# A change to a kernel

A Trainium2 kernel in raw Bass. Each change is traced through the code before it is run; then its result is given, and at the end why.

## The inputs

From the reference program:

~~~python
kernel_name = 'mk_macaron_d1_jaxref_r4_3ccc56'
~~~

The reference program's inputs, by name, type and shape:

~~~text
L0_attn_x: float32 [8, 512, 256]
L0_attn_wq_w: float32 [256, 256]
L0_attn_wk_w: float32 [256, 256]
L0_attn_wv_w: float32 [256, 256]
L0_attn_q_norm_w: float32 [256]
L0_attn_k_norm_w: float32 [256]
L0_attn_alpha_w: float32 [1, 16384]
L0_attn_theta_w: float32 [1, 16384]
L0_attn_eta_w: float32 [1, 16384]
L0_attn_mem_w0: float32 [512, 256]
L0_attn_mem_w1: float32 [256, 512]
L0_attn_mem_ln_w: float32 [256]
L0_ffn_router_w: float32 [256, 8]
L0_ffn_router_b: float32 [8]
L0_ffn_sw1: float32 [256, 512]
L0_ffn_sb1: float32 [512]
L0_ffn_sw2: float32 [512, 256]
L0_ffn_sb2: float32 [256]
L0_ffn_rw1: float32 [8, 256, 512]
L0_ffn_rb1: float32 [8, 512]
L0_ffn_rw2: float32 [8, 512, 256]
L0_ffn_rb2: float32 [8, 256]
~~~

## The kernel

This version passes the check below. Parts that the changes do not touch are left out, as marked.

~~~python
# ... lines 1 to 5 stand in the diff
NM = S // CH
NT = B * CH // 128
TOK = NT * 128
I = 512
E = 8
NU = E + 1
DC, IC = D // 128, I // 128
WE = DC * I + IC * D
MEMW = IC * D + DC * I + D
# ... lines 15 to 31 stand in the diff
        self.sem, self.per = sem, per
    def at(self, occurrence, k=None):
        return occurrence * self.per + (self.per if k is None else k)
def macaron_kernel(nc, x_in, w_experts, w_attn, mem_in, consts_in, out):
    F, H = mybir.dt.float32, mybir.dt.float16
# ... lines 37 to 39 left out
    with ctx:
        def sb(name, shape, dt=F):
            return ctx.enter_context(nc.sbuf_tensor(name, shape, dt))
        def ev(name, per=1):
            return Event(ctx.enter_context(nc.semaphore(name)), per)
# ... lines 45 to 50 left out
        cst = sb("cst", [128, NC_COLS])
# ... lines 52 to 57 left out
        mem = sb("mem", [128, MEMW])
        sur = sb("sur", [128, MEMW])
        w1n = sb("w1n", [128, DC, I])
        reg_a = sb("reg_a", [128, MEMW])
        reg_b = sb("reg_b", [128, WE])
        reg_c = sb("reg_c", [128, NT, D])
        reg_d = sb("reg_d", [128, NT, D])
        reg_e = sb("reg_e", [128, NT * D])
        reg_f = sb("reg_f", [128, DC, TOK])
        kn = sb("kn", [128, NT, D])
        kv = sb("kv", [128, NT, D])
        hp = sb("hp", [128, NT, I])
        d2 = sb("d2", [128, NT, I])
# ... lines 71 to 73 left out
        lg = sb("lg", [128, 10, NT, E])
# ... lines 75 to 79 left out
        ones = cst[:, C_ONE:C_ONE + 128]
        aw = cst[:, C_AW:C_AW + 3 * D].rearrange("p (g d) -> p g d", g=3)
        knb, qnb = cst[:, C_KN:C_KN + D], cst[:, C_QN:C_QN + D]
# ... lines 83 to 101 stand in the diff
        mem_ln = mem[:, IC * D + DC * I:MEMW]
        at_sm = [0]
        def col(n):
# ... lines 105 to 115 stand in the diff
        waited = [col(1) for _ in range(5)]
        def bank(name):
            return ctx.enter_context(nc.psum_tensor(name, [128, 512], F))
# ... lines 119 to 130 stand in the diff
        ones_col = ev("shared_weight_set")
        mm1_ps = ev("hidden_in_psum", IC)
# ... lines 133 to 143 left out
        ln_lo = [ev(f"{n}_lnT_lo", DC) for n in nm]
        lg_ps, lg_v = ev("logits_in_psum"), ev("router_steps", 19)
        ex_ok = ev("router_exp")
        wt_ps, wt_ok = ev("weightsT_in_psum"), ev("weightsT_copied")
        b_ps, b_ok = ev("bias_in_psum", 2), ev("bias_added", 2)
        g_v, g_ps, g_th, g_ok = ev("gate_dots", 3), ev("gates_in_psum"), ev("gate_tanh", 2), ev("gates", 2)
# ... lines 150 to 160 stand in the diff
        bw, dy_ok = ev("backward_steps", 6), ev("dy_done", NT)
        dln_ps, dln_ok = ev("dln_in_psum"), ev("dln_copied")
        dyt_ps, dyt_ok = ev("dyT_in_psum", DC), ev("dyT_copied", DC)
        dh_ps, dz_ok = ev("dh_in_psum", NT), ev("dz_done", NT)
        dw_ps, dw_ok, dw_sq = ev("dW_in_psum", 4), ev("dW_copied", 4), ev("grad_squares", 2)
# ... lines 166 to 171 stand in the diff
        @block.sync
        def _(sp_eng):
            eng = sp_eng
            def load_x(M, src):
                eng.dma_start(xt[:, M % 2, :, :].rearrange("p j d -> p (j d)"), src)\
                   .then_inc(x_ld.sem, 16)
# ... lines 178 to 183 stand in the diff
                eng.wait_ge(w_lo.sem, w_lo.at(k - 2))
                if k < NU:
                    eng.dma_start(stage[k % 2], w_experts[:, k, :]).then_inc(stage_ld[k % 2].sem, 16)
                else:
                    eng.dma_start(stage[k % 2][:, 0:3 * DC * D], w_attn).then_inc(stage_ld[k % 2].sem, 16)
# ... lines 189 to 207 left out
            eng.wait_ge(x_st.sem, x_st.at(2 * NM - 1))
        @block.gpsimd
        def _(pool):
            pool.memset(neg_half, -0.5).then_inc(pool_c.sem, 1)
# ... lines 212 to 217 stand in the diff
                pool.tensor_tensor(var_eps[n], mv[:, n, :, 1], ln_eps, ALU.add)\
                    .then_inc(ln_ve[n].sem, 1)
                pool.wait_ge(ln_ve[n].sem, ln_ve[n].at(occ))
                pool.tensor_tensor(rstd[n], var_eps[n], neg_half, ALU.pow).then_inc(ln_rs[n].sem, 1)
            def rms_inv(ms, ms_eps, r, have, mid, done, occ):
                pool.wait_ge(have.sem, have.at(occ))
                pool.tensor_tensor(ms_eps, ms, rms_eps, ALU.add).then_inc(mid.sem, 1)
                pool.wait_ge(mid.sem, mid.at(occ))
                pool.tensor_tensor(r, ms_eps, neg_half, ALU.pow).then_inc(done.sem, 1)
            def k_rms(a):
# ... lines 228 to 242 stand in the diff
                ln_rstd(1, a)
                k_rms(a)
                y_rms(a)
            ln_rstd(0, 0)
            ln_rstd(0, 1)
# ... lines 248 to 255 stand in the diff
                ln_rstd(0, M + 1)
        @block.tensor
        def _(pe):
            def products(out_ap, pairs):
                for n, (lhs, rhs) in enumerate(pairs):
                    last = pe.matmul(out_ap, lhs, rhs, start=(n == 0), stop=(n == len(pairs) - 1))
                return last
            def guard(*waits):
                for event, value in waits:
                    pe.wait_ge(event.sem, value)
# ... lines 266 to 276 left out
            def mm2(M, e):
                u = NU * M + e
                pe.wait_ge(hid_lo.sem, hid_lo.at(u))
                for b in range(2):
                    if not (isinstance(M, int) and M == 0 and e == 0):
                        pe.wait_ge(acc_ok.sem, acc_ok.at(u - 1, b + 1))
                    for j in (2 * b, 2 * b + 1):
# ... lines 284 to 289 left out
                        last = products(ps_y[b][:, (j % 2) * D:(j % 2 + 1) * D], pairs)
                    last.then_inc(mm2_ps.sem, 1)
            def transposes(src, banks, done, occ_wait, *guards):
                guard(occ_wait, *guards)
                for c, ps in enumerate(banks):
                    for j in range(NT):
# ... lines 296 to 302 stand in the diff
                for j in range(NT):
                    t = slice(j * 128, (j + 1) * 128)
                    pairs = []
# ... lines 306 to 309 left out
                    last = products(ps_s[2][:, j * E:(j + 1) * E], pairs)
                last.then_inc(lg_ps.sem, 1)
            def weights_t(M):
                guard((lg_v, lg_v.at(M)))
                for j in range(NT):
                    last = pe.transpose(ps_s[3][0:NU, j * 128:(j + 1) * 128], wgt[:, j, :], ident)
                last.then_inc(wt_ps.sem, 1)
# ... lines 317 to 323 left out
            def gates(a, *guards):
                guard((g_v, g_v.at(a)), *guards)
                pe.matmul(ps_s[2][:, 0:NT], blk, gate_in[:, 0:NT], start=True, stop=True)
                pe.matmul(ps_s[2][:, NT:NT + 2], ones, gate_in[:, NT:NT + 2], start=True, stop=True)\
                  .then_inc(g_ps.sem, 1)
# ... lines 329 to 338 left out
            def project_kv(a, *guards):
                project(a, 0, 2 * D, lambda j: ps_s[j][:, :], *guards)
            def project_q(a, *guards):
                project(a, 2 * DC * D, D, lambda j: ps_s[j // 2][:, (j % 2) * D:(j % 2 + 1) * D], *guards)
            def k_t(a, *guards):
                transposes(kn, ps_s[2:4], kt_ps, (k_ok, k_ok.at(a)), *guards)
            def z(a, *guards):
# ... lines 346 to 353 stand in the diff
                guard((ht_ok, ht_ok.at(a)))
# ... lines 355 to 367 stand in the diff
                    t = slice(j * 128, (j + 1) * 128)
                    products(ps_s[j][:, :], [(dyt[:, c, t], w1n[:, c, :]) for c in range(DC)])\
                        .then_inc(dh_ps.sem, 1)
            def dw(a):
                guard((dz_ok, dz_ok.at(a)))
                for b in range(2):
                    for c in (2 * b, 2 * b + 1):
                        last = products(ps_s[b][:, (c % 2) * D:(c % 2 + 1) * D],
# ... lines 376 to 380 left out
                        .then_inc(dw_ps.sem, 1)
            def w1_natural(a, *guards):
# ... lines 383 to 389 stand in the diff
                guard((ln_lo[0], ln_lo[0].at(M)))
# ... lines 391 to 393 left out
                for e in range(NU):
# ... lines 395 to 401 left out
                    for step in fill.get(2 * e + 1, ()):
                        step()
# ... lines 404 to 429 stand in the diff
            guard((rw_l, rw_l.at(0)))
            router(0)
# ... lines 432 to 434 left out
            with pe.Fori(1, NM - 1) as M:
                experts(M, scan_fill(M - 1, M))
# ... lines 437 to 464 stand in the diff
                act.wait_ge(stage_ld[k % 2].sem, stage_ld[k % 2].at(k // 2))
                if k < NU:
                    copy(we_hi[:, k, :], stage[k % 2], SW).then_inc(w_hi.sem, 1)
                else:
                    copy(wa_hi[:, :], stage[k % 2][:, 0:3 * DC * D], SW).then_inc(w_hi.sem, 1)
# ... lines 470 to 487 left out
            def ln_high(n, occ):
                dst, banks = (fx_hi[:, occ % 2, :, :], ps_s[2:4]) if n == 0 else (ax_hi, ps_s[0:2])
                for c in range(DC):
                    act.wait_ge(ln_tp[n].sem, ln_tp[n].at(occ, c + 1))
                    copy(dst[:, c, :], banks[c][:, :], SX).then_inc(ln_hi[n].sem, 1)
            def router_exp(M):
                act.wait_ge(lg_v.sem, lg_v.at(M, 3))
                act.activation(lg[:, 2, :, :], lg[:, 1, :, :], ACT.Exp).then_inc(ex_ok.sem, 1)
            def weights_t(M):
                act.wait_ge(wt_ps.sem, wt_ps.at(M))
                copy(d2[0:NU, 0, :], ps_s[3][0:NU, :]).then_inc(wt_ok.sem, 1)
            def gates(a):
                act.wait_ge(g_ps.sem, g_ps.at(a))
# ... lines 501 to 510 stand in the diff
                    act.wait_ge(p_sq.sem, p_sq.at(a, j))
# ... lines 512 to 546 stand in the diff
                for j in range(NT):
                    copy(pr[:, j, :], pr[:, j, :], y_r[:, j:j + 1]).then_inc(dy_ok.sem, 1)
            def dyt_copy(a):
                act.wait_ge(dln_ps.sem, dln_ps.at(a))
                copy(grad[:, IC * D + DC * I:MEMW], ps_s[0][:, 0:D]).then_inc(dln_ok.sem, 1)
                for c in range(DC):
                    act.wait_ge(dyt_ps.sem, dyt_ps.at(a, c + 1))
                    copy(dyt[:, c, :], ps_s[2 + c][:, :]).then_inc(dyt_ok.sem, 1)
# ... lines 555 to 561 stand in the diff
                act.wait_ge(dln_ok.sem, dln_ok.at(a))
                act.activation(junk, grad[:, IC * D + DC * I:MEMW], ACT.Square, accum_out=nrm[:, 1:2])\
                   .then_inc(dw_sq.sem, 1)
# ... lines 565 to 571 stand in the diff
                    if e < NU - 1:
# ... lines 573 to 577 left out
                    for step in fill.get(2 * e + 1, ()):
                        step()
# ... lines 580 to 599 stand in the diff
                        lambda: h_t(a, False), lambda: y(a), lambda: y_norm(a)]
            act.wait_ge(c_in.sem, c_in.at(0))
            copy(rw_hi[:, :], cst[:, C_RW:C_RW + DC * E], SW).then_inc(rw_h.sem, 1)
            ln_high(0, 0)
            split_weights(0)
            router_exp(0)
# ... lines 606 to 628 stand in the diff
        def _(dve):
            def low(dst, src, hi, scale):
                return dve.scalar_tensor_tensor(dst, src, scale, hi, ALU.mult, ALU.subtract)
            def over_d(c):
                return c.unsqueeze(2).to_broadcast([128, NT, D])
            def over_tiles(row, n=D):
                return row.unsqueeze(1).to_broadcast([128, NT, n])
# ... lines 636 to 646 left out
            def accumulate(M, e):
# ... lines 648 to 654 left out
                for b in range(2):
                    dve.wait_ge(mm2_ps.sem, mm2_ps.at(u, b + 1))
                    for j in (2 * b, 2 * b + 1):
                        w = wacc[:, M % 2, j, e:e + 1] if e < E else 0.5 / (SH * SW)
                        x = xt[:, M % 2, j, :]
                        last = dve.scalar_tensor_tensor(x, ps_y[b][:, (j % 2) * D:(j % 2 + 1) * D], w, x,
# ... lines 661 to 667 stand in the diff
                for j in range(NT):
                    dve.bn_stats(stats[:, n, j, :], xt[:, occ % 2, j, :]).then_inc(ln_st[n].sem, 1)
                dve.wait_ge(ln_st[n].sem, ln_st[n].at(occ))
# ... lines 671 to 674 left out
                for j in range(NT):
                    dve.tensor_scalar(dst[:, j, :], xt[:, occ % 2, j, :], mv[:, n, j, 0:1],
                                      rstd[n][:, j:j + 1], ALU.subtract, ALU.mult).then_inc(ln_xn[n].sem, 1)
            def ln_low(n, occ):
                f_lo, f_hi = fx_lo[:, occ % 2, :, :], fx_hi[:, occ % 2, :, :]
                dst, hi, banks = (f_lo, f_hi, ps_s[2:4]) if n == 0 else (ax_lo, ax_hi, ps_s[0:2])
# ... lines 681 to 688 stand in the diff
                    dve.wait_ge(lg_v.sem, lg_v.at(M, k[0]))
                def over_e(c):
# ... lines 691 to 699 stand in the diff
                step(dve.tensor_reduce(tot, lg[:, 2, :, :], AX.X, ALU.add))
# ... lines 701 to 722 left out
            def gate_dots(a):
                k = [0]
                def step(ins):
                    k[0] += 1
                    ins.then_inc(g_v.sem, 1)
                    dve.wait_ge(g_v.sem, g_v.at(a, k[0]))
# ... lines 729 to 731 left out
                for g in range(3):
                    dst = gate_in if g == 0 else gate_dot[:, g * NT:(g + 1) * NT]
                    for j in range(NT):
                        last = dve.tensor_tensor_reduce(out=products[g][:, j, :], in0=xna[:, j, :], in1=aw[:, g, :],
                                                        scale=1.0, scalar=0.0, op0=ALU.mult, op1=ALU.add,
                                                        accum_out=dst[:, j:j + 1])
# ... lines 738 to 740 left out
            def gates(a):
                dve.wait_ge(g_th.sem, g_th.at(a))
                dve.tensor_scalar(gate[:, :], gate_tanh[:, :], 0.5, 0.5, ALU.mult, ALU.add).then_inc(g_ok.sem, 1)
                dve.wait_ge(g_ok.sem, g_ok.at(a, 1))
# ... lines 745 to 753 stand in the diff
                for j in range(NT):
                    dve.scalar_tensor_tensor(kn[:, j, :], sp[:, j, 0:D], k_r[:, j:j + 1], weight,
                                             ALU.mult, ALU.mult).then_inc(k_ok.sem, 1)
            def project_kv(a):
                project(a, 2 * D, lambda j: ps_s[j][:, :], knb, True)
                dve.wait_ge(k_ok.sem, k_ok.at(a))
                dve.scalar_tensor_tensor(kv[:, :, :], sp[:, :, D:2 * D], -0.5 / (SX * SW), kn[:, :, :],
                                         ALU.mult, ALU.add).then_inc(kv_ok.sem, 1)
            def project_q(a):
                project(a, D, lambda j: ps_s[j // 2][:, (j % 2) * D:(j % 2 + 1) * D], qnb, False)
            def z(a):
                for j in range(NT):
# ... lines 766 to 777 stand in the diff
                def step(ins):
                    k[0] += 1
                    ins.then_inc(event.sem, 1)
                    dve.wait_ge(event.sem, event.at(occ, k[0]))
                return step
            def backward_pred(a):
# ... lines 784 to 811 left out
            def dz_step(a):
                for j in range(NT):
                    dve.wait_ge(dh_ps.sem, dh_ps.at(a, j + 1))
                    dve.scalar_tensor_tensor(dz[:, j, :], d2[:, j, :], 1.0, ps_s[j][:, :], ALU.add, ALU.mult)\
                       .then_inc(dz_ok.sem, 1)
            def norm_sum(a):
                dve.wait_ge(dw_sq.sem, dw_sq.at(a))
                dve.scalar_tensor_tensor(nrm_sum, nrm[:, 1:2], 1.0 / 128, nrm[:, 0:1], ALU.mult, ALU.add)\
                   .then_inc(n_v.sem, 1)
# ... lines 821 to 848 left out
            def attn_ln(a):
# ... lines 850 to 909 stand in the diff
    import numpy as np
    import concourse.bacc as bacc
    from concourse import mybir as mb
    from concourse.bass_utils import run_bass_kernel_spmd
    def get(name):
        return np.asarray(inputs["L0_" + name])
    def by_rows(w):
        return w.reshape(-1, 128, w.shape[1]).transpose(1, 0, 2).reshape(128, -1)
    def on_all(row):
        return np.broadcast_to(row.reshape(1, -1), (128, row.size))
# ... lines 920 to 926 left out
    mem = np.concatenate([by_rows(w1.T), by_rows(w0.T), on_all(get("attn_mem_ln_w"))], 1)
    f32 = x.dtype
    p = np.arange(128)
    b1 = np.concatenate([get("ffn_rb1"), get("ffn_sb1")[None]]).reshape(NU * IC, 128).T
    b2 = np.zeros((128, D), f32)
# ... lines 932 to 940 stand in the diff
    nc = bacc.Bacc("TRN2", target_bir_lowering=False, num_devices=1)
    args = {n: nc.dram_tensor(n, a.shape, mb.dt.from_np(a.dtype), kind="ExternalInput").ap()
# ... lines 943 to 947 left out
~~~

## The check

Each version is built for the chip and then run in the instruction-level simulator with its race detector on. The run must end, and the outputs must be finite and agree with the reference within bounds. A version can fail by a data race, a semaphore race, a deadlock, NaN or inf, wrong values, a read of memory that it has not written, or a refusal by the build. The simulator fills memory that was never written with NaN and refuses most reads of bytes that still belong to an earlier tile.

## Change 1, to the kernel above

~~~diff
--- before.py
+++ after.py
@@ -1,5 +1,5 @@
 import concourse.bass as bass
-from concourse import bass_isa, mybir
+from concourse import mybir
 from contextlib import ExitStack
 B, S, D = 8, 512, 256
 CH = 64
@@ -15,17 +15,21 @@
 SX = 64.0
 SW = 64.0
 SH = 16.0
+SK = 16.0
 LN_EPS, RMS_EPS = 1e-5, 1e-6
+H_SCALE = 0.5 * SH / (SK * SW)
 GRAD = 2.0 * 0.01 / (B * CH * D)
-C_ID, C_BLK, C_ONE = 0, 128, 256
-C_AW = 384
-C_KN = C_AW + 3 * D
-C_QN = C_KN + D
-C_B1 = C_QN + D
+C_ID = 0
+C_B1 = C_ID + 128
 C_RB = C_B1 + NU * IC
 C_REV = C_RB + E
 C_RW = C_REV + E
-C_B2 = C_RW + DC * E
+C_BLK = C_RW + DC * E
+C_ONE = C_BLK + 128
+C_AW = C_ONE + 128
+C_KN = C_AW + 3 * D
+C_QN = C_KN + D
+C_B2 = C_QN + D
 NC_COLS = C_B2 + D
 class Event:
     def __init__(self, sem, per):
@@ -83,19 +87,28 @@
         rb = cst[:, C_RB:C_RB + E]
         rev = cst[:, C_REV:C_REV + E]
         b2 = cst[0:NU, C_B2:C_B2 + D]
+        def parts(region, chunks, width):
+            both = region.bitcast(H)
+            n = chunks * width
+            return tuple(both[:, k * n:(k + 1) * n].rearrange("p (c w) -> p c w", c=chunks) for k in range(2))
         stage = [reg_a[:, 0:WE], reg_b[:, :]]
         tnh = reg_a[:, 0:NT * I].rearrange("p (j i) -> p j i", j=NT)
-        ht = reg_a[:, 0:IC * TOK].rearrange("p (c t) -> p c t", c=IC)
+        ht_hi, ht_lo = parts(reg_a[:, 0:IC * TOK], IC, TOK)
         grad = reg_a
         sp = reg_b[:, :].rearrange("p (j i) -> p j i", j=NT)
         dz = sp
         xna, yn = reg_c, reg_c
-        xnf, gy = reg_d, reg_d
-        half = reg_e[:, :].bitcast(H)
-        ax_hi = half[:, 0:DC * TOK].rearrange("p (c t) -> p c t", c=DC)
-        ax_lo = half[:, DC * TOK:2 * DC * TOK].rearrange("p (c t) -> p c t", c=DC)
+        gy = reg_d
+        reg_b4 = reg_b[:, 0:NT * D].rearrange("p (j d) -> p j d", j=NT)
+        def xnf(M):
+            return reg_d if isinstance(M, int) and M < 2 else reg_b4
+        ax_hi, ax_lo = parts(reg_e[:, :], DC, TOK)
         pr = reg_e[:, :].rearrange("p (j d) -> p j d", j=NT)
-        kt, dyt = reg_f, reg_f
+        kt_hi, kt_lo = parts(reg_f[:, :, :].rearrange("p c t -> p (c t)"), DC, TOK)
+        dyt = reg_f
+        w0_hi, w0_lo = parts(d2[:, 2:4, :].rearrange("p a i -> p (a i)"), DC, I)
+        w1_hi, w1_lo = parts(reg_d[:, :, :].rearrange("p j d -> p (j d)"), IC, D)
+        tnh_q = hp
         junk = reg_f[:, 0, 0:D]
         mem_w1t = mem[:, 0:IC * D].rearrange("p (c d) -> p c d", c=IC)
         mem_w0t = mem[:, IC * D:IC * D + DC * I].rearrange("p (c i) -> p c i", c=DC)
@@ -105,11 +118,11 @@
             at_sm[0] += n
             return sm[:, at_sm[0] - n:at_sm[0]]
         var_eps, rstd = [col(NT), col(NT)], [col(NT), col(NT)]
-        neg_half, pos_half, ln_eps, rms_eps = col(NT), col(1), col(NT), col(NT)
+        neg_half, pos_half, ln_eps, rms_eps, unscale = col(NT), col(1), col(NT), col(NT), col(NT)
         gate_dot = col(3 * NT)
         gate_in, gate_tanh, gate = col(NT + 2), col(NT + 2), col(NT + 2)
         k_ms, k_ms_eps, k_r = col(NT), col(NT), col(NT)
-        y_ms, y_ms_eps, y_r = col(NT), col(NT), col(NT)
+        y_ms, y_ms_eps, y_r, y_rs = col(NT), col(NT), col(NT), col(NT)
         dot, dot_neg = col(NT), col(NT)
         nrm, nrm_sum, nrm_all, nrm_root = col(2), col(1), col(1), col(1)
         nrm_c = [col(1) for _ in range(3)]
@@ -119,12 +132,12 @@
         ps_h = [bank(f"ps_h{i}") for i in range(2)]
         ps_y = [bank(f"ps_y{i}") for i in range(2)]
         ps_s = [bank(f"ps_s{i}") for i in range(4)]
-        c_in = ev("constants_loaded", 16)
+        c_in, c_rest = ev("constants_loaded", 16), ev("more_constants_loaded", 16)
         mem_ld = ev("memory_loaded", 16)
         stage_ld = [ev(f"stage{i}_loaded", 16) for i in range(2)]
         x_ld = ev("x_loaded", 16)
         x_st = ev("x_stored", 16)
-        pool_c = ev("pool_constants", 4)
+        pool_c = ev("pool_constants", 5)
         w_hi, w_lo = ev("weights_hi"), ev("weights_lo")
         rw_h, rw_l = ev("router_weights_hi"), ev("router_weights_lo")
         nscale = ev("norm_weights_scaled")
@@ -150,11 +163,11 @@
         p_ps, p_th, p_s = ev("proj_in_psum", NT), ev("proj_tanh", NT), ev("proj_silu", NT)
         p_sq, p_ve, p_r = ev("k_mean_square", NT), ev("k_ms_eps"), ev("k_rms_inv")
         k_ok, kv_ok = ev("k_done", NT), ev("k_minus_v")
-        kt_ps, kt_ok = ev("kT_in_psum", DC), ev("kT_copied", DC)
+        kt_ps, kt_h, kt_ok = ev("kT_in_psum", DC), ev("kT_hi", DC), ev("kT_lo", DC)
         z_ps, z_th, h_ok = ev("z_in_psum", NT), ev("z_tanh", NT), ev("hidden_mem", NT)
         d2_ok = ev("silu_derivative", 2)
-        ht_ps, ht_ok = ev("hT_in_psum", IC), ev("hT_copied", IC)
-        y_ps, y_sq, y_ve, y_ri = ev("y_in_psum", 2), ev("y_mean_square", NT), ev("y_ms_eps"), ev("y_rms_inv")
+        ht_ps, ht_h, ht_ok = ev("hT_in_psum", IC), ev("hT_hi", IC), ev("hT_lo", IC)
+        y_ps, y_sq, y_ve, y_ri = ev("y_in_psum", 2), ev("y_mean_square", NT), ev("y_ms_eps"), ev("y_rms_inv", 2)
         y_n = ev("y_normalised", NT)
         pred_v = ev("memory_out", 2)
         x_att = ev("attention_added")
@@ -166,6 +179,7 @@
         n_v, n_sum, n_rt = ev("norm_partial"), ev("norm_summed"), ev("norm_root")
         clip = ev("clip_steps", 4)
         sur_ok = ev("surprise_updated")
+        mem_hi, mem_lo = ev("memory_hi", 2), ev("memory_lo", 2)
         mem_ok = ev("memory_in_place")
         w1_ps, w1_ok = ev("w1_in_psum", DC), ev("w1_copied", DC)
         block = ctx.enter_context(nc.Block())
@@ -178,6 +192,8 @@
             eng.dma_start(xt[:, 0, :, :].rearrange("p j d -> p (j d)"), x_in[:, 0, :]).then_inc(x_ld.sem, 16)
             for k in range(2):
                 eng.dma_start(stage[k], w_experts[:, k, :]).then_inc(stage_ld[k].sem, 16)
+            eng.dma_start(cst[:, C_BLK:NC_COLS], consts_in[:, C_BLK:NC_COLS]).then_inc(c_rest.sem, 16)
+            eng.dma_start(mem[:, :], mem_in).then_inc(mem_ld.sem, 16)
             eng.wait_ge(x_ld.sem, x_ld.at(0))
             load_x(1, x_in[:, 1, :])
             for k in range(2, NU + 1):
@@ -212,6 +228,7 @@
             pool.memset(pos_half, 0.5).then_inc(pool_c.sem, 1)
             pool.memset(ln_eps, LN_EPS).then_inc(pool_c.sem, 1)
             pool.memset(rms_eps, RMS_EPS).then_inc(pool_c.sem, 1)
+            pool.memset(unscale, 1.0 / (SH * SW)).then_inc(pool_c.sem, 1)
             pool.wait_ge(pool_c.sem, pool_c.at(0))
             def ln_rstd(n, occ):
                 pool.wait_ge(ln_mv[n].sem, ln_mv[n].at(occ))
@@ -228,15 +245,19 @@
                 rms_inv(k_ms, k_ms_eps, k_r, p_sq, p_ve, p_r, a)
             def y_rms(a):
                 rms_inv(y_ms, y_ms_eps, y_r, y_sq, y_ve, y_ri, a)
-            def scan(a, next_tile=None):
+                pool.wait_ge(y_ri.sem, y_ri.at(a, 1))
+                pool.tensor_tensor(y_rs, y_r, unscale, ALU.mult).then_inc(y_ri.sem, 1)
+            def scan(a, next_tile=None, after_y=None):
                 ln_rstd(1, a)
                 k_rms(a)
                 if next_tile is not None:
                     ln_rstd(0, next_tile)
                 y_rms(a)
+                if after_y is not None:
+                    after_y()
                 pool.wait_ge(n_v.sem, n_v.at(a))
                 pool.tensor_tensor(waited[4], rms_eps[:, 0:1], rms_eps[:, 0:1], ALU.add)
-                pool.partition_all_reduce(nrm_all, nrm_sum, 128, bass_isa.ReduceOp.add).then_inc(n_sum.sem, 1)
+                pool.partition_all_reduce(nrm_all, nrm_sum, 128, bass.bass_isa.ReduceOp.add).then_inc(n_sum.sem, 1)
                 pool.wait_ge(n_sum.sem, n_sum.at(a))
                 pool.tensor_tensor(nrm_root, nrm_all, pos_half, ALU.pow).then_inc(n_rt.sem, 1)
             def apply(a):
@@ -248,8 +269,9 @@
             with pool.Fori(1, NM - 1) as M:
                 scan(M - 1, M + 1)
             scan(NM - 2)
-            scan(NM - 1)
-            apply(NM)
+            scan(NM - 1, after_y=lambda: ln_rstd(1, NM))
+            k_rms(NM)
+            y_rms(NM)
             ln_rstd(0, NM)
             with pool.Fori(NM, 2 * NM - 1) as M:
                 apply(M + 1)
@@ -296,7 +318,7 @@
                         last = pe.transpose(ps[:, j * 128:(j + 1) * 128], src[:, j, c * 128:(c + 1) * 128], ident)
                     last.then_inc(done.sem, 1)
             def ln_t(n, occ, *guards):
-                src, banks = (xnf, ps_s[2:4]) if n == 0 else (xna, ps_s[0:2])
+                src, banks = (xnf(occ), ps_s[2:4]) if n == 0 else (xna, ps_s[0:2])
                 transposes(src, banks, ln_tp[n], (ln_xn[n], ln_xn[n].at(occ)), *guards)
             def router(M, *guards):
                 guard((ln_lo[0], ln_lo[0].at(M)), *guards)
@@ -346,8 +368,11 @@
                 guard((kt_ok, kt_ok.at(a)), *guards)
                 for j in range(NT):
                     t = slice(j * 128, (j + 1) * 128)
-                    products(ps_s[j][:, :], [(kt[:, c, t], mem_w0t[:, c, :]) for c in range(DC)])\
-                        .then_inc(z_ps.sem, 1)
+                    pairs = []
+                    for c in range(DC):
+                        pairs += [(kt_hi[:, c, t], w0_hi[:, c, :]), (kt_hi[:, c, t], w0_lo[:, c, :]),
+                                  (kt_lo[:, c, t], w0_hi[:, c, :])]
+                    products(ps_s[j][:, :], pairs).then_inc(z_ps.sem, 1)
             def h_t(a, *guards):
                 transposes(hp, ps_s, ht_ps, (h_ok, h_ok.at(a)), *guards)
             def y(a):
@@ -355,13 +380,16 @@
                 for b in range(2):
                     for j in (2 * b, 2 * b + 1):
                         t = slice(j * 128, (j + 1) * 128)
-                        last = products(ps_s[b][:, (j % 2) * D:(j % 2 + 1) * D],
-                                        [(ht[:, c, t], mem_w1t[:, c, :]) for c in range(IC)])
+                        pairs = []
+                        for c in range(IC):
+                            pairs += [(ht_hi[:, c, t], w1_hi[:, c, :]), (ht_hi[:, c, t], w1_lo[:, c, :]),
+                                      (ht_lo[:, c, t], w1_hi[:, c, :])]
+                        last = products(ps_s[b][:, (j % 2) * D:(j % 2 + 1) * D], pairs)
                     last.then_inc(y_ps.sem, 1)
             def dln_dyt(a):
                 guard((dy_ok, dy_ok.at(a)))
                 products(ps_s[0][:, 0:D], [(ones, gy[:, j, :]) for j in range(NT)]).then_inc(dln_ps.sem, 1)
-                transposes(pr, ps_s[2:4], dyt_ps, (w1_ok, w1_ok.at(a)))
+                transposes(pr, ps_s[2:4], dyt_ps, (dy_ok, dy_ok.at(a)))
             def dh(a):
                 guard((dyt_ok, dyt_ok.at(a)), (dln_ok, dln_ok.at(a)))
                 for j in range(NT):
@@ -383,7 +411,7 @@
                 guard((mem_ok, mem_ok.at(a)), *guards)
                 for dc in range(DC):
                     for c in range(IC):
-                        last = pe.transpose(ps_s[2 + dc][:, c * 128:(c + 1) * 128],
+                        last = pe.transpose(ps_s[dc][:, c * 128:(c + 1) * 128],
                                             mem_w1t[:, c, dc * 128:(dc + 1) * 128], ident)
                     last.then_inc(w1_ps.sem, 1)
             def experts(M, fill, first=False):
@@ -404,26 +432,25 @@
             def scan_fill(a, M, more=True):
                 fill = {
                     2: [lambda: ln_t(1, a), lambda: weights_t(M)],
-                    3: [lambda: gates(a)],
-                    4: [lambda: project_kv(a, (g_th, g_th.at(a)), (wt_ok, wt_ok.at(M)))],
-                    5: [lambda: biases(M, (p_s, p_s.at(a)))],
-                    6: [lambda: k_t(a)],
-                    7: [lambda: z(a, (b_ok, b_ok.at(M)), (mem_ok, mem_ok.at(a)))],
+                    3: [lambda: w1_natural(a, (ln_lo[1], ln_lo[1].at(a)))],
+                    4: [lambda: project_kv(a, (w1_ok, w1_ok.at(a)), (wt_ok, wt_ok.at(M)))],
+                    5: [lambda: biases(M, (p_s, p_s.at(a))), lambda: gates(a)],
+                    6: [lambda: k_t(a, (g_th, g_th.at(a)))],
+                    7: [lambda: z(a, (b_ok, b_ok.at(M)), (mem_lo, mem_lo.at(a)))],
                     9: [lambda: h_t(a)],
-                    11: [lambda: y(a)],
-                    12: [lambda: w1_natural(a)],
-                    15: [lambda: dln_dyt(a)],
-                    16: [lambda: dh(a)],
-                    17: [lambda: dw(a)],
+                    10: [lambda: y(a)],
+                    13: [lambda: dln_dyt(a)],
+                    14: [lambda: dh(a)],
+                    15: [lambda: dw(a)],
                 }
                 if more:
                     fill[8] = [lambda: ln_t(0, M + 1, (h_ok, h_ok.at(a)))]
                     fill[9] = [lambda: h_t(a, (ln_lo[0], ln_lo[0].at(M + 1)))]
-                    fill[10] = [lambda: router(M + 1, (ht_ok, ht_ok.at(a)))]
-                    fill[12] = [lambda: w1_natural(a, (lg_v, lg_v.at(M + 1, 1)))]
+                    fill[11] = [lambda: router(M + 1, (ht_ok, ht_ok.at(a)))]
+                    fill[13] = [lambda: guard((lg_v, lg_v.at(M + 1, 1))), lambda: dln_dyt(a)]
                 return fill
             def apply_steps(a, *guards):
-                return [lambda: ln_t(1, a, *guards), lambda: project_q(a, (b_ok, b_ok.at(a - 1))), lambda: k_t(a),
+                return [lambda: ln_t(1, a, *guards), lambda: project_q(a), lambda: k_t(a),
                         lambda: z(a), lambda: h_t(a), lambda: y(a)]
             guard((c_in, c_in.at(0)))
             ln_t(0, 0)
@@ -437,28 +464,30 @@
             experts(NM - 1, scan_fill(NM - 2, NM - 1, more=False))
             tail = scan_fill(NM - 1, NM - 1, more=False)
             tail[2].pop()
-            del tail[5]
+            tail[5].pop(0)
             for place in sorted(tail):
                 for step in tail[place]:
                     step()
-            for step in apply_steps(NM, (dw_ok, dw_ok.at(NM - 1)), (mem_ok, mem_ok.at(NM))):
+            for step in apply_steps(NM, (dw_ok, dw_ok.at(NM - 1)))[0:3]:
+                step()
+            guard((mem_lo, mem_lo.at(NM)))
+            for step in apply_steps(NM)[3:]:
                 step()
             ln_t(0, NM)
             router(NM)
             def apply_fill(M):
                 steps = apply_steps(M + 1)
-                return {2: [lambda: weights_t(M)], 4: steps[0:1],
-                        5: [lambda: biases(M, (ln_lo[1], ln_lo[1].at(M + 1)))], 6: steps[1:2], 8: steps[2:3],
-                        9: steps[3:4], 11: steps[4:5], 13: steps[5:6],
-                        16: [lambda: ln_t(0, M + 1)], 17: [lambda: router(M + 1)]}
+                return {2: [steps[0], lambda: weights_t(M)], 4: steps[1:2],
+                        5: [lambda: biases(M, (p_s, p_s.at(M + 1)))], 6: steps[2:3],
+                        7: [lambda: guard((b_ok, b_ok.at(M))), steps[3]], 9: steps[4:5], 10: steps[5:6],
+                        14: [lambda: ln_t(0, M + 1)], 15: [lambda: router(M + 1)]}
             with pe.Fori(NM, 2 * NM - 1) as M:
                 experts(M, apply_fill(M))
             M = 2 * NM - 1
             experts(M, {2: [lambda: weights_t(M)], 5: [lambda: biases(M)]})
         @block.scalar
         def _(act):
-            act.dma_start(cst[:, :], consts_in).then_inc(c_in.sem, 16)
-            act.dma_start(mem[:, :], mem_in).then_inc(mem_ld.sem, 16)
+            act.dma_start(cst[:, 0:C_BLK], consts_in[:, 0:C_BLK]).then_inc(c_in.sem, 16)
             def copy(dst, src, scale=1.0):
                 return act.activation(dst, src, ACT.Copy, scale=scale)
             def split_weights(k):
@@ -501,10 +530,10 @@
                 act.activation(gate_tanh[:, 0:NT], ps_s[2][:, 0:NT], ACT.Tanh, scale=0.5).then_inc(g_th.sem, 1)
                 act.activation(gate_tanh[:, NT:NT + 2], ps_s[2][:, NT:NT + 2], ACT.Tanh, scale=0.5 / B)\
                    .then_inc(g_th.sem, 1)
-            def project(a, width, where, ready):
+            def project(a, width, where, ready, dst):
                 for j in range(NT):
                     act.wait_ge(p_ps.sem, p_ps.at(a, ready(j)))
-                    act.activation(tnh[:, j, 0:width], where(j), ACT.Tanh, scale=0.5 / (SX * SW))\
+                    act.activation(dst[:, j, 0:width], where(j), ACT.Tanh, scale=0.5 / (SX * SW))\
                        .then_inc(p_th.sem, 1)
                 for j in range(NT):
                     act.wait_ge(p_s.sem, p_s.at(a, j + 1))
@@ -512,35 +541,35 @@
                     act.activation(junk, sp[:, j, 0:D], ACT.Square, scale=1.0 / (2 * SX * SW * D ** 0.5),
                                    accum_out=k_ms[:, j:j + 1]).then_inc(p_sq.sem, 1)
             def project_kv(a):
-                project(a, 2 * D, lambda j: ps_s[j][:, :], lambda j: j + 1)
+                project(a, 2 * D, lambda j: ps_s[j][:, :], lambda j: j + 1, tnh)
             def project_q(a):
                 project(a, D, lambda j: ps_s[j // 2][:, (j % 2) * D:(j % 2 + 1) * D],
-                        lambda j: 2 * (j // 2) + 2)
+                        lambda j: 2 * (j // 2) + 2, tnh_q)
             def k_t(a):
                 act.wait_ge(p_sq.sem, p_sq.at(a))
                 for c in range(DC):
                     act.wait_ge(kt_ps.sem, kt_ps.at(a, c + 1))
-                    copy(kt[:, c, :], ps_s[2 + c][:, :]).then_inc(kt_ok.sem, 1)
+                    copy(kt_hi[:, c, :], ps_s[2 + c][:, :], SK).then_inc(kt_h.sem, 1)
             def z(a):
                 for j in range(NT):
                     act.wait_ge(z_ps.sem, z_ps.at(a, j + 1))
-                    act.activation(tnh[:, j, :], ps_s[j][:, :], ACT.Tanh, scale=0.5).then_inc(z_th.sem, 1)
+                    act.activation(tnh[:, j, :], ps_s[j][:, :], ACT.Tanh, scale=0.5 / (SK * SW)).then_inc(z_th.sem, 1)
             def h_t(a, backward):
                 if backward:
                     act.wait_ge(d2_ok.sem, d2_ok.at(a))
                 for c in range(IC):
                     act.wait_ge(ht_ps.sem, ht_ps.at(a, c + 1))
-                    copy(ht[:, c, :], ps_s[c][:, :], 0.5).then_inc(ht_ok.sem, 1)
+                    copy(ht_hi[:, c, :], ps_s[c][:, :], H_SCALE).then_inc(ht_h.sem, 1)
             def y(a):
                 for j in range(NT):
                     act.wait_ge(y_ps.sem, y_ps.at(a, j // 2 + 1))
                     act.wait_ge(y_sq.sem, y_sq.at(a, j))
                     act.activation(junk, ps_s[j // 2][:, (j % 2) * D:(j % 2 + 1) * D], ACT.Square,
-                                   scale=1.0 / D ** 0.5, accum_out=y_ms[:, j:j + 1]).then_inc(y_sq.sem, 1)
+                                   scale=1.0 / (SH * SW * D ** 0.5), accum_out=y_ms[:, j:j + 1]).then_inc(y_sq.sem, 1)
             def y_norm(a):
                 act.wait_ge(y_ri.sem, y_ri.at(a))
                 for j in range(NT):
-                    copy(yn[:, j, :], ps_s[j // 2][:, (j % 2) * D:(j % 2 + 1) * D], y_r[:, j:j + 1])\
+                    copy(yn[:, j, :], ps_s[j // 2][:, (j % 2) * D:(j % 2 + 1) * D], y_rs[:, j:j + 1])\
                         .then_inc(y_n.sem, 1)
             def dy(a):
                 act.wait_ge(bw.sem, bw.at(a))
@@ -555,7 +584,8 @@
             def dw(a):
                 for b in range(4):
                     act.wait_ge(dw_ps.sem, dw_ps.at(a, b + 1))
-                    copy(grad[:, b * 512:(b + 1) * 512], ps_s[b][:, :], 0.5).then_inc(dw_ok.sem, 1)
+                    copy(grad[:, b * 512:(b + 1) * 512], ps_s[b][:, :], 0.5 / (SK * SW) if b < 2 else 0.5)\
+                        .then_inc(dw_ok.sem, 1)
                 act.wait_ge(dw_ok.sem, dw_ok.at(a))
                 act.activation(d2[:, :, :].rearrange("p j i -> p (j i)"), grad[:, 0:IC * D + DC * I],
                                ACT.Square, accum_out=nrm[:, 0:1]).then_inc(dw_sq.sem, 1)
@@ -565,7 +595,11 @@
             def w1_natural(a):
                 for c in range(DC):
                     act.wait_ge(w1_ps.sem, w1_ps.at(a, c + 1))
-                    copy(w1n[:, c, :], ps_s[2 + c][:, :]).then_inc(w1_ok.sem, 1)
+                    copy(w1n[:, c, :], ps_s[c][:, :]).then_inc(w1_ok.sem, 1)
+            def memory_high(occ):
+                act.wait_ge(mem_ok.sem, mem_ok.at(occ))
+                copy(w0_hi, mem_w0t, SW).then_inc(mem_hi.sem, 1)
+                copy(w1_hi, mem_w1t, SW).then_inc(mem_hi.sem, 1)
             def experts(M, fill, prep=()):
                 hidden(M, 0)
                 for e in range(NU):
@@ -580,20 +614,21 @@
             def scan_fill(a, M, more=True):
                 fill = {
                     2: [lambda: ln_high(1, a), lambda: weights_t(M)],
-                    3: [lambda: gates(a)],
+                    3: [lambda: w1_natural(a)],
                     4: [lambda: project_kv(a)],
+                    5: [lambda: gates(a)],
                     6: [lambda: k_t(a)],
                     7: [lambda: z(a)],
                     9: [lambda: h_t(a, True)],
-                    11: [lambda: y(a)],
-                    12: [lambda: y_norm(a), lambda: w1_natural(a)],
-                    14: [lambda: dy(a)],
-                    15: [lambda: dyt_copy(a)],
-                    17: [lambda: dw(a)],
+                    10: [lambda: y(a), lambda: y_norm(a)],
+                    12: [lambda: dy(a)],
+                    13: [lambda: dyt_copy(a)],
+                    15: [lambda: dw(a)],
+                    17: [lambda: memory_high(a + 1)],
                 }
                 if more:
                     fill[8] = [lambda: ln_high(0, M + 1)]
-                    fill[10] = [lambda: router_exp(M + 1)]
+                    fill[13] = [lambda: router_exp(M + 1), lambda: dyt_copy(a)]
                 return fill
             def apply_steps(a):
                 return [lambda: ln_high(1, a), lambda: project_q(a), lambda: k_t(a), lambda: z(a),
@@ -606,23 +641,28 @@
             split_weights(1)
             experts(0, {2: [lambda: weights_t(0)], 8: [lambda: ln_high(0, 1)],
                         10: [lambda: router_exp(1)]}, prep=range(NU - 1))
+            memory_high(0)
             with act.Fori(1, NM - 1) as M:
                 experts(M, scan_fill(M - 1, M))
             experts(NM - 1, scan_fill(NM - 2, NM - 1, more=False))
             tail = scan_fill(NM - 1, NM - 1, more=False)
             tail[2].pop()
+            del tail[17]
             for place in sorted(tail):
                 for step in tail[place]:
                     step()
-            for step in apply_steps(NM):
+            for step in apply_steps(NM)[0:3]:
+                step()
+            memory_high(NM)
+            for step in apply_steps(NM)[3:]:
                 step()
             ln_high(0, NM)
             router_exp(NM)
             with act.Fori(NM, 2 * NM - 1) as M:
                 steps = apply_steps(M + 1)
-                experts(M, {2: [lambda: weights_t(M)], 4: steps[0:1], 6: steps[1:2], 8: steps[2:3],
-                            9: steps[3:4], 11: steps[4:5], 13: steps[5:6], 14: steps[6:7],
-                            16: [lambda: ln_high(0, M + 1)], 17: [lambda: router_exp(M + 1)]})
+                experts(M, {2: [steps[0], lambda: weights_t(M)], 4: steps[1:2], 6: steps[2:3],
+                            7: steps[3:4], 9: steps[4:5], 10: steps[5:7],
+                            14: [lambda: ln_high(0, M + 1)], 15: [lambda: router_exp(M + 1)]})
             M = 2 * NM - 1
             experts(M, {2: [lambda: weights_t(M)]})
         @block.vector
@@ -661,7 +701,7 @@
                                                         ALU.mult, ALU.add)
                     last.then_inc(acc_ok.sem, 1)
             def layer_norm(n, occ, *waits):
-                dst = xnf if n == 0 else xna
+                dst = xnf(occ) if n == 0 else xna
                 for event, value in waits:
                     dve.wait_ge(event.sem, value)
                 dve.memset(waited[2 * n], 0.0)
@@ -681,8 +721,13 @@
                 for c in range(DC):
                     dve.wait_ge(ln_hi[n].sem, ln_hi[n].at(occ, c + 1))
                     low(dst[:, c, :], banks[c][:, :], hi[:, c, :], SX).then_inc(ln_lo[n].sem, 1)
+            def logits(M):
+                dve.wait_ge(lg_ps.sem, lg_ps.at(M))
+                dve.scalar_tensor_tensor(lg[:, 0, :, :], ps_s[2][:, 0:NT * E].rearrange("p (j e) -> p j e", j=NT),
+                                         1.0 / (SX * SW), over_tiles(rb, E), ALU.mult, ALU.add)\
+                   .then_inc(lg_v.sem, 1)
             def router(M):
-                k = [0]
+                k = [1]
                 def step(ins):
                     k[0] += 1
                     ins.then_inc(lg_v.sem, 1)
@@ -691,9 +736,7 @@
                     return c.unsqueeze(2).to_broadcast([128, NT, E])
                 top, rnk, tot, inv = lg[:, 3, :, 0], lg[:, 3, :, 1], lg[:, 3, :, 2], lg[:, 3, :, 3]
                 prob, rest, eq, order, s1, s2 = (lg[:, n, :, :] for n in range(4, 10))
-                dve.wait_ge(lg_ps.sem, lg_ps.at(M))
-                step(dve.scalar_tensor_tensor(lg[:, 0, :, :], ps_s[2][:, 0:NT * E].rearrange("p (j e) -> p j e", j=NT),
-                                              1.0 / (SX * SW), over_tiles(rb, E), ALU.mult, ALU.add))
+                dve.wait_ge(lg_v.sem, lg_v.at(M, 1))
                 step(dve.tensor_reduce(top, lg[:, 0, :, :], AX.X, ALU.max))
                 step(dve.tensor_tensor(lg[:, 1, :, :], lg[:, 0, :, :], over_e(top), ALU.subtract))
                 dve.wait_ge(ex_ok.sem, ex_ok.at(M))
@@ -745,9 +788,10 @@
                 dve.tensor_scalar(gate[:, NT:NT + 1], gate_tanh[:, NT:NT + 1], -0.5, 0.5, ALU.mult, ALU.add)\
                    .then_inc(g_ok.sem, 1)
             def project(a, width, where, weight, with_v):
+                src = tnh if with_v else tnh_q
                 for j in range(NT):
                     dve.wait_ge(p_th.sem, p_th.at(a, j + 1) if with_v else p_th.at(a, 2 * (j // 2) + 2))
-                    dve.scalar_tensor_tensor(sp[:, j, 0:width], tnh[:, j, 0:width], 1.0, where(j),
+                    dve.scalar_tensor_tensor(sp[:, j, 0:width], src[:, j, 0:width], 1.0, where(j),
                                              ALU.add, ALU.mult).then_inc(p_s.sem, 1)
                 dve.wait_ge(p_r.sem, p_r.at(a))
                 dve.wait_ge(p_s.sem, p_s.at(a))
@@ -766,12 +810,24 @@
                     dve.wait_ge(z_th.sem, z_th.at(a, j + 1))
                     dve.scalar_tensor_tensor(hp[:, j, :], tnh[:, j, :], 1.0, ps_s[j][:, :], ALU.add, ALU.mult)\
                        .then_inc(h_ok.sem, 1)
+            def k_low(a):
+                for c in range(DC):
+                    dve.wait_ge(kt_h.sem, kt_h.at(a, c + 1))
+                    low(kt_lo[:, c, :], ps_s[2 + c][:, :], kt_hi[:, c, :], SK).then_inc(kt_ok.sem, 1)
+            def h_low(a):
+                for c in range(IC):
+                    dve.wait_ge(ht_h.sem, ht_h.at(a, c + 1))
+                    low(ht_lo[:, c, :], ps_s[c][:, :], ht_hi[:, c, :], H_SCALE).then_inc(ht_ok.sem, 1)
+            def memory_low(occ):
+                for n, (dst, src, hi) in enumerate(((w0_lo, mem_w0t, w0_hi), (w1_lo, mem_w1t, w1_hi))):
+                    dve.wait_ge(mem_hi.sem, mem_hi.at(occ, n + 1))
+                    low(dst, src, hi, SW).then_inc(mem_lo.sem, 1)
             def derivative(a):
                 dve.wait_ge(h_ok.sem, h_ok.at(a))
                 dve.scalar_tensor_tensor(d2[:, :, :], tnh[:, :, :], 1.0, hp[:, :, :], ALU.subtract, ALU.mult)\
                    .then_inc(d2_ok.sem, 1)
                 dve.wait_ge(d2_ok.sem, d2_ok.at(a, 1))
-                dve.scalar_tensor_tensor(d2[:, :, :], d2[:, :, :], -0.5, tnh[:, :, :], ALU.mult, ALU.add)\
+                dve.scalar_tensor_tensor(d2[:, :, :], d2[:, :, :], -0.5 / (SK * SW), tnh[:, :, :], ALU.mult, ALU.add)\
                    .then_inc(d2_ok.sem, 1)
             def step_of(event, occ, first=0):
                 k = [first]
@@ -850,60 +906,70 @@
                 return lambda: layer_norm(1, a, (acc_ok, acc_ok.at(NU * a + E)), (b_ok, b_ok.at(a)))
             def scan_fill(a, M, more=True):
                 fill = {
-                    0: [attn_ln(a), lambda: gate_dots(a)],
-                    2: [lambda: ln_low(1, a)],
-                    3: [lambda: gates(a)],
+                    0: [attn_ln(a)],
+                    2: [lambda: ln_low(1, a), lambda: gate_dots(a)],
                     4: [lambda: project_kv(a)],
                     5: [lambda: biases(M)],
+                    6: [lambda: gates(a), lambda: k_low(a)],
                     7: [lambda: z(a)],
                     8: [lambda: derivative(a)],
-                    12: [lambda: backward_pred(a)],
-                    14: [lambda: backward_rms(a)],
-                    16: [lambda: dz_step(a)],
-                    17: [lambda: norm_sum(a), lambda: update(a)],
+                    9: [lambda: h_low(a)],
+                    11: [lambda: backward_pred(a)],
+                    12: [lambda: backward_rms(a)],
+                    14: [lambda: dz_step(a)],
+                    16: [lambda: norm_sum(a)],
+                    17: [lambda: update(a), lambda: memory_low(a + 1)],
                 }
                 if more:
-                    fill[6] = [lambda: layer_norm(0, M + 1, (x_ld, x_ld.at(M + 1)))]
+                    fill[6].append(lambda: layer_norm(0, M + 1, (x_ld, x_ld.at(M + 1))))
                     fill[8] = [lambda: ln_low(0, M + 1), lambda: derivative(a)]
-                    fill[10] = [lambda: router(M + 1)]
+                    fill[11].insert(0, lambda: logits(M + 1))
+                    fill[13] = [lambda: router(M + 1)]
                 return fill
             def apply_steps(a):
-                return [lambda: layer_norm(1, a, (x_ld, x_ld.at(a))), lambda: ln_low(1, a),
-                        lambda: project_q(a), lambda: z(a), lambda: output_y(a)]
+                return [lambda: layer_norm(1, a, (x_ld, x_ld.at(a))), lambda: ln_low(1, a), lambda: project_q(a),
+                        lambda: k_low(a), lambda: z(a), lambda: h_low(a), lambda: output_y(a)]
             dve.wait_ge(c_in.sem, c_in.at(0))
-            dve.tensor_scalar(cst[:, C_KN:C_KN + 2 * D], cst[:, C_KN:C_KN + 2 * D], 0.5 / (SX * SW), None,
-                              ALU.mult).then_inc(nscale.sem, 1)
             dve.memset(wgt[:, :, E:NU], 1.0).then_inc(ones_col.sem, 1)
             dve.wait_ge(rw_h.sem, rw_h.at(0))
             low(rw_lo[:, :], cst[:, C_RW:C_RW + DC * E], rw_hi[:, :], SW).then_inc(rw_l.sem, 1)
             layer_norm(0, 0, (x_ld, x_ld.at(0)))
             ln_low(0, 0)
             split_weights(0)
+            logits(0)
             router(0)
             split_weights(1)
             experts(0, {5: [lambda: biases(0)], 6: [lambda: layer_norm(0, 1, (x_ld, x_ld.at(1)))],
-                        8: [lambda: ln_low(0, 1)], 10: [lambda: router(1)]}, prep=range(NU - 1))
+                        8: [lambda: ln_low(0, 1)], 10: [lambda: logits(1), lambda: router(1)]}, prep=range(NU - 1))
             dve.wait_ge(mem_ld.sem, mem_ld.at(0))
+            dve.memset(sur[:, :], 0.0).then_inc(mem_ok.sem, 1)
+            memory_low(0)
+            dve.wait_ge(c_rest.sem, c_rest.at(0))
+            dve.tensor_scalar(cst[:, C_KN:C_KN + 2 * D], cst[:, C_KN:C_KN + 2 * D], 0.5 / (SX * SW), None,
+                              ALU.mult).then_inc(nscale.sem, 1)
             dve.wait_ge(nscale.sem, nscale.at(0))
-            dve.memset(sur[:, :], 0.0).then_inc(mem_ok.sem, 1)
             with dve.Fori(1, NM - 1) as M:
                 experts(M, scan_fill(M - 1, M))
             experts(NM - 1, scan_fill(NM - 2, NM - 1, more=False))
             tail = scan_fill(NM - 1, NM - 1, more=False)
             del tail[5]
+            steps = apply_steps(NM)
+            tail[14].append(steps[0])
+            tail[16] += [steps[1]]
+            tail[17] = [lambda: update(NM - 1)] + steps[2:4] + [lambda: memory_low(NM)] + steps[4:]
             for place in sorted(tail):
                 for step in tail[place]:
                     step()
-            for step in apply_steps(NM):
-                step()
             layer_norm(0, NM, (x_att, x_att.at(0)))
             ln_low(0, NM)
+            logits(NM)
             router(NM)
             with dve.Fori(NM, 2 * NM - 1) as M:
                 steps = apply_steps(M + 1)
-                experts(M, {2: steps[0:1], 4: steps[1:2], 5: [lambda: biases(M)], 6: steps[2:3], 9: steps[3:4],
-                            14: [steps[4], lambda: layer_norm(0, M + 1, (x_att, x_att.at(M + 1 - NM)))],
-                            16: [lambda: ln_low(0, M + 1)], 17: [lambda: router(M + 1)]})
+                experts(M, {0: steps[0:1], 2: steps[1:2], 4: steps[2:3], 5: [lambda: biases(M)], 6: steps[3:4],
+                            7: steps[4:5], 9: steps[5:6],
+                            11: [steps[6], lambda: layer_norm(0, M + 1, (x_att, x_att.at(M + 1 - NM)))],
+                            14: [lambda: ln_low(0, M + 1)], 15: [lambda: logits(M + 1), lambda: router(M + 1)]})
             M = 2 * NM - 1
             experts(M, {5: [lambda: biases(M)]})
 def kernel(**inputs):
@@ -932,9 +998,9 @@
     b2[0:E], b2[E] = get("ffn_rb2"), get("ffn_sb2")
     gate_w = [np.concatenate([get(f"attn_{n}_w").reshape(CH, D)] * 2) for n in ("theta", "alpha", "eta")]
     consts = np.concatenate([
-        np.eye(128, dtype=f32), (p[:, None] // CH == p[None] // CH).astype(f32), np.ones((128, 128), f32),
-        *gate_w, on_all(get("attn_k_norm_w")), on_all(get("attn_q_norm_w")), b1,
-        on_all(get("ffn_router_b")), on_all(np.arange(E, 0, -1).astype(f32)), by_rows(get("ffn_router_w")), b2], 1)
+        np.eye(128, dtype=f32), b1, on_all(get("ffn_router_b")), on_all(np.arange(E, 0, -1).astype(f32)),
+        by_rows(get("ffn_router_w")), (p[:, None] // CH == p[None] // CH).astype(f32), np.ones((128, 128), f32),
+        *gate_w, on_all(get("attn_k_norm_w")), on_all(get("attn_q_norm_w")), b2], 1)
     arrays = {"x_in": x, "w_experts": w_experts, "w_attn": w_attn, "mem_in": mem,
               "consts_in": consts}
     arrays = {n: np.ascontiguousarray(a) for n, a in arrays.items()}
~~~

### Trace

1. The diff, in order.
- The import drops `bass_isa`; the call becomes `bass.bass_isa`.
- `SK` and `H_SCALE` are added and the `C_*` columns reordered.
- Region views become fp16 halves: `ht_hi/lo` in `reg_a`, `kt_hi/lo` in `reg_f`, `w0_*` in `d2[:, 2:4]`, `w1_*` in `reg_d`. `xnf(M)` picks `reg_d` or `reg_b4`, and `tnh_q = hp`.
- New small columns `unscale` and `y_rs`; new events `c_rest`, `kt_h`, `ht_h`, `mem_hi`, `mem_lo`; `y_ri` goes to 2 and `pool_c` to 5.
- Sync queue: loads for `cst[:, C_BLK:NC_COLS]` and `mem`; the scalar queue keeps only `cst[:, 0:C_BLK]`.
- Pool: `y_rs`, `after_y`, tail order.
- PE: three-product `z` and `y`, `w1_natural` into `ps_s[0:2]`, moved fill places, tail edits.
- ACT: high halves, scales, `memory_high`, moved places.
- DVE: `logits`, `k_low`, `h_low`, `memory_low`, moved places, a later `nscale`, tail edits.
- Host: `consts` concatenated in the new order.

2. Columns. DC=2, IC=4, NT=4, TOK=512, NU=9, NM=8. `C_B1`=128, `C_RB`=164, `C_REV`=172, `C_RW`=180, `C_BLK`=196, `C_ONE`=324, `C_AW`=452, `C_KN`=1220, `C_QN`=1476, `C_B2`=1732, `NC_COLS`=1988. The host order is eye, b1, router b, rev, router w, blk, ones, gates, k, q, b2, and it matches.

3. Halves. `ht_hi` covers fp32 columns 0..1023 of `reg_a` and `ht_lo` 1024..2047, both over `tnh`. Could `ht_hi` overwrite `tnh` while `derivative` reads it? ACT's `h_t` waits `d2_ok.at(a)`, both increments, and `h_low` waits `ht_h` after that. In the apply phase PE's `h_t` waits all of `h_ok`, so DVE has finished with `tnh`. Closed.

4. `kt_hi` is `reg_f[:, 0, :]` and `kt_lo` is `reg_f[:, 1, :]`. `junk` lies in `kt_hi`. The `Square` in `y` waits `y_ps`, which PE raises after `z` has read `kt_hi`; the Trainium skill says matmuls complete in program order. `dyt_copy` waits on still later PE work. Closed.

5. `w0_*` in `d2[:, 2:4]`: `derivative(a)` overwrites it after `h_ok`, hence after `z` has read it. The next write, `memory_high(a + 1)`, waits `mem_ok`, behind `update`, `norm_sum` and `dw_sq`. `weights_t` touches only `d2[0:NU, 0, :]`. `w1_*` in `reg_d`: the backward steps overwrite it after `y`, and it is refilled behind the same `mem_ok`. `memory_high(0)` follows `ln_high(0, 1)` on ACT, by which time PE has read `xnf(1)`. Closed.

6. `reg_b4`: `layer_norm(0, M + 1)` at DVE 6 overwrites `sp`. ACT's read of `sp` ends before `p_r`, which DVE awaits in `project`. `dz_step` waits `dh_ps` at PE 14, after `ln_t` at PE 8 has read it. Closed.

7. `tnh_q = hp` at a=8: PE runs `apply_steps(NM, (dw_ok, dw_ok.at(NM - 1)))`, so `dw(7)` has read `hp` before the projection that ACT awaits. Closed.

8. Split constants: who reads columns 196 and up, and under which wait? `blk`, `ones`, `aw`, `knb` serve the scan and `qnb` the apply phase, after DVE's `dve.wait_ge(c_rest.sem, c_rest.at(0))`; PE's `gates` follows through `g_v`. `b2 = cst[0:NU, C_B2:C_B2 + D]` is different. The M=0 pass runs `biases(0)` at place 5, while DVE reaches the `c_rest` wait only after its whole `experts(0, ...)`.

9. The body of PE's `biases` is left out, but those lines are unchanged and so cannot name `c_rest`, a name this diff creates. The expert biases multiply the transposed weights by the second bias, the only evident purpose of `b2`. Does a wait reach that load otherwise? PE waits `c_in`, which now covers only columns 0..195. `stage_ld` waits concern other DMAs, two of them issued before this load and the rest after it. The Trainium skill's DMA page says completion is not FIFO per issuing engine, so a later stage load's count does not prove these bytes landed. The printed lines show no order between this DMA's write of columns 1732..1987 and PE's read at M=0.

10. `gates` moved from 3 to 5, after `project_kv`, which fills `ps_s[0..3]` entirely. `gates` writes `ps_s[2][:, 0:NT]` and `ps_s[2][:, NT:NT + 2]`. Has bank `ps_s[2]` been emptied? In the loop the list is `5: [lambda: biases(M, (p_s, p_s.at(a))), lambda: gates(a)]`. At a=0 PE waits p_s>=4, at a=6 p_s>=28. DVE increments `p_s` after reading each `where(j)`, having waited `p_th` from ACT's read. Closed in the loop.

11. The tail, a=7: `tail[5].pop(0)`. That removes `biases` along with its guard on p_s>=32. PE then issues `project_kv(7)` and directly `gates(7)`, whose one guard is `(g_v, g_v.at(a))`, g_v>=24. DVE raises `g_v` in `gate_dots` at place 2, before `project_kv` at place 4, so that wait can be met before DVE has read any projection bank.

12. What orders the readers? ACT reads `ps_s[2][:, 0:512]` in `Tanh` after `p_ps.at(7, 3)`; DVE reads the same columns after `p_th.at(7, 3)`. Neither happens before PE's `gates` matmul: PE's wait depends only on `gate_dots`, complete by then. The matmul writes columns 0..5 of `ps_s[2]` over values both engines still need. Before the change the tail ran `gates` ahead of `project_kv`, and `del tail[5]` lost no such protection. The next PE guard, `g_th` in `k_t`, comes too late. The Trainium skill's PSUM page calls a TensorE write against a ScalarE or VectorE read of one bank × quadrant a collision.

13. Remaining places. `w1_natural` writes `ps_s[0:2]` after `ln_lo[1]`, and `project_kv` waits `w1_ok`. `y_ri` with per 2: `at(a, 1)` then `at(a)`, both raised by Pool. `logits` makes the first `lg_v` increment and `router` counts on from 1, so the total of 19 is kept. PE `z` waits `mem_lo`, raised twice per occasion by `memory_low`. No cycle appears in these.

14. Weighing. Two orders are missing: the `b2` load against `biases(0)`, met first, and the tail's `gates(7)` over `ps_s[2]` while ACT and DVE read it. The first rests in part on unprinted lines; the second is present on every schedule. Either way the forecast is two unordered accesses to one memory, reported by the race detector.

Verdict before the run: it fails with a data race (chance of passing: 4 in 100).

### Result

The version failed with a data race.

~~~text
PsumBankConflict: PSUM bank conflict (core 0): Activation READ(ps_s2) and the earlier PE WRITE(ps_s2) both use PSUM bank 6, partitions 0-31, and nothing orders them: the earlier instruction is PE instruction #6820 and engine Activation is only synchronized with PE instructions through #6812.
Prior Instruction I-3398 :  PE Matmult out=[dt.float32@ps_s2_set+4:[[512, 128], [1, 2]]] in=[dt.float32@sm_set+49:[[128, 128], [1, 2]], dt.float32@cst_set+324:[[1988, 128], [1, 128]]] start_tensor_calc=True stop_tensor_calc=True tile_size=(128, 128) tile_position=(0, 0)  update:S[gates_in_psum]++1
Current Instruction I-6633 : ACT Activation wait:S[proj_in_psum]>=31 out=[dt.float32@reg_a_set+1024:[[2304, 128], [1, 512]]] in=[dt.float32@ps_s2_set:[[512, 128], [1, 512]], 0, 0.0001220703125, 0] func=ActivationFunctionType.Tanh  update:S[proj_tanh]++1
~~~

## Trying a fix

Steps 11 and 12 found this: PE #6820, writing `ps_s2_set+4`, is the second matmul of `gates(7)`, and the Activation read under `proj_in_psum`>=31 is the tile-2 `Tanh`. The repair restores the `p_s` wait that `tail[5].pop(0)` dropped with `biases`.

~~~diff
--- before.py
+++ after.py
@@ -465,5 +465,5 @@
             tail = scan_fill(NM - 1, NM - 1, more=False)
             tail[2].pop()
-            tail[5].pop(0)
+            tail[5] = [lambda: gates(NM - 1, (p_s, p_s.at(NM - 1)))]
             for place in sorted(tail):
                 for step in tail[place]:
~~~

The wait needs `p_s` at 32, which DVE reaches after its last projection read, itself behind the matching `p_th`. So both readers leave `ps_s[2]` before `gates(7)` writes it. No cycle arises: those increments precede DVE's `p_r` wait and need nothing from `gates`. The M=0 bias pass, suspected in step 9, was not what the message reported and is left alone. The main risk is a hidden fault in the reordered tail or apply pass. Chance of passing: 80 in 100.

The patched version passed the check.

The run confirms that the restored wait suffices for the check; the patched version was not run on a chip. It cures the fault and keeps the moved `gates`. It asks a little more than bank `ps_s[2]` needs: 31, DVE's third read, would do. The next PE step waits `k_ok`, which comes later still. The pass does not show what orders the M=0 bias pass.

## Why change 1 failed

The rule that decides is on the Trainium skill's PSUM page: a TensorE write and a ScalarE or VectorE access to one bank × quadrant need an order between them, whichever columns they touch.

Before the change the tail ran `gates` at place 3, and `project_kv` at place 4 waited `g_th`, so the gate columns had been read before the projection filled the bank. A chip could be harmed too: that page reports wrong reads in a collision, and columns 0 to 5 are overwritten while possibly still needed (not run).

The trace in hindsight. Steps 11 and 12 decided it. Step 12 is false in "The next PE guard, `g_th` in `k_t`": `transposes` waits `k_ok` first, which comes too late as well.

Step 14 is false in "met first": the check reported `gates`, and the patched version keeps the `b2` load lines. Its "Two orders are missing" is shown for `gates` alone. Steps 8 and 9 rested on the left-out body of `biases`; the pass shows only that the simulator did not object. Step 9 goes too far in "a later stage load's count does not prove these bytes landed": both loads span 128 partitions, so by the DMA page's rule each uses 16 engines, and each engine's increment lands only after that engine's earlier writes. Whether PE waits for such a later load before `biases(0)` is not printed (not run on a chip).

Step 5 is false in "The next write, `memory_high(a + 1)`": the `Square` in ACT's `dw` writes all of `d2` first. The `mem_ok` that `memory_high` awaits is behind that `Square`'s `dw_sq`, so the closing stands.

To carry over. When a peeled tail deletes a step from an engine's list of work, check which waits that step carried for the steps behind it, above all if the same change has moved a PSUM writer behind it.
